# Startup of the first FFN phase: load order, first layer norm, tensor-engine order with filler matmuls, and the split of the expert-weight row loads

A Trainium2 kernel in raw Bass, reviewed for correctness before it was run.

## The reference

~~~python
import numpy as np
import jax
import jax.numpy as jnp
def _softmax(x, axis=-1):
    return jax.nn.softmax(x, axis=axis)
def _gelu(x):
    return jax.nn.gelu(x, approximate=True)
def _silu(x):
    return jax.nn.silu(x)
def _sigmoid(x):
    return jax.nn.sigmoid(x)
def _layernorm(x, axis=-1, eps=1e-05):
    m = jnp.mean(x, axis=axis, keepdims=True)
    v = jnp.var(x, axis=axis, keepdims=True)
    return (x - m) / jnp.sqrt(v + eps)
def _scatter_add(tgt, idx, src, axis=0):
    return tgt.at[idx].add(src)
def _segment_sum(src, seg, n):
    return jax.ops.segment_sum(src, seg, n)
kernel_name = 'mk_macaron_d1_jaxref_r8_12f43a'
def setup_inputs(seed: int=0):
    np.random.seed(seed)
    _w = jnp.asarray
    def _L0_attn_setup():
        import jax, jax.numpy as jnp
        import numpy as np
        def _rope_cos_sin(m, d, dtype=jnp.float32):
            i = jnp.arange(d // 2, dtype=dtype)
            theta = jnp.power(jnp.asarray(10000.0, dtype), -2.0 * (i - 1.0) / d)
            pos = jnp.arange(m, dtype=dtype)
            ang = pos[:, None] * theta[None, :]
            return (jnp.cos(ang), jnp.sin(ang))
        def _rotate(t, cos, sin):
            te = t[..., 0::2]
            to = t[..., 1::2]
            re = te * cos + to * sin
            ro = -te * sin + to * cos
            return jnp.stack((re, ro), axis=-1).reshape(t.shape)
        key = jax.random.key(seed)
        k1, k2, k3, k4 = jax.random.split(key, 4)
        b, m, d = (4, 256, 128)
        scale = 1.0 / np.sqrt(d)
        return {'x': jax.random.normal(k1, (b, m, d), dtype=jnp.float32), 'w_q': jax.random.normal(k2, (d, d), dtype=jnp.float32) * scale, 'w_k': jax.random.normal(k3, (d, d), dtype=jnp.float32) * scale, 'w_v': jax.random.normal(k4, (d, d), dtype=jnp.float32) * scale}
    _L0_attn_in = _L0_attn_setup()
    def _L0_ffn_setup():
        import jax, jax.numpy as jnp
        import numpy as np
        from jax import lax
        DIM = 128
        INTER = 64
        N_EXPERTS = 16
        TOPK = 4
        ROUTE_SCALE = 2.5
        VOCAB = 4000
        def _silu_and_mul(gu):
            gate, up = jnp.split(gu, 2, axis=-1)
            return jax.nn.silu(gate) * up
        key = jax.random.key(seed)
        ks = jax.random.split(key, 8)
        x = jax.random.normal(ks[0], (2, 64, DIM), dtype=jnp.float32)
        input_ids = jax.random.randint(ks[1], (2, 64), 0, VOCAB)
        s = 0.02
        gate_w = jax.random.normal(ks[2], (N_EXPERTS, DIM), dtype=jnp.float32) * s
        gate_b = jax.random.normal(ks[3], (N_EXPERTS,), dtype=jnp.float32) * s
        w13 = jax.random.normal(ks[4], (N_EXPERTS, 2 * INTER, DIM), dtype=jnp.float32) * s
        w2 = jax.random.normal(ks[5], (N_EXPERTS, DIM, INTER), dtype=jnp.float32) * s
        w13_s = jax.random.normal(ks[6], (2 * INTER, DIM), dtype=jnp.float32) * s
        w2_s = jax.random.normal(ks[7], (DIM, INTER), dtype=jnp.float32) * s
        return {'x': x, 'input_ids': input_ids, 'gate_w': gate_w, 'gate_b': gate_b, 'w13': w13, 'w2': w2, 'w13_s': w13_s, 'w2_s': w2_s}
    _L0_ffn_in = _L0_ffn_setup()
    _d = {'L0_attn_x': _L0_attn_in['x'], 'L0_attn_w_q': _L0_attn_in['w_q'], 'L0_attn_w_k': _L0_attn_in['w_k'], 'L0_attn_w_v': _L0_attn_in['w_v'], 'L0_ffn_input_ids': _L0_ffn_in['input_ids'], 'L0_ffn_gate_w': _L0_ffn_in['gate_w'], 'L0_ffn_gate_b': _L0_ffn_in['gate_b'], 'L0_ffn_w13': _L0_ffn_in['w13'], 'L0_ffn_w2': _L0_ffn_in['w2'], 'L0_ffn_w13_s': _L0_ffn_in['w13_s'], 'L0_ffn_w2_s': _L0_ffn_in['w2_s']}
    _x0 = _d['L0_attn_x']
    _d['L0_attn_x'] = jax.random.normal(jax.random.fold_in(jax.random.key(seed), 1), (8, 1024, 128), dtype=_x0.dtype)
    del _x0
    return _d
def reference(L0_attn_x, L0_attn_w_q, L0_attn_w_k, L0_attn_w_v, L0_ffn_input_ids, L0_ffn_gate_w, L0_ffn_gate_b, L0_ffn_w13, L0_ffn_w2, L0_ffn_w13_s, L0_ffn_w2_s):
    def _L0_attn_ref(x, w_q, w_k, w_v):
        import jax, jax.numpy as jnp
        import numpy as np
        def _rope_cos_sin(m, d, dtype=jnp.float32):
            i = jnp.arange(d // 2, dtype=dtype)
            theta = jnp.power(jnp.asarray(10000.0, dtype), -2.0 * (i - 1.0) / d)
            pos = jnp.arange(m, dtype=dtype)
            ang = pos[:, None] * theta[None, :]
            return (jnp.cos(ang), jnp.sin(ang))
        def _rotate(t, cos, sin):
            te = t[..., 0::2]
            to = t[..., 1::2]
            re = te * cos + to * sin
            ro = -te * sin + to * cos
            return jnp.stack((re, ro), axis=-1).reshape(t.shape)
        b, m, d = x.shape
        q = jnp.einsum('bmd,ed->bme', x, w_q)
        k = jnp.einsum('bmd,ed->bme', x, w_k)
        v = jnp.einsum('bmd,ed->bme', x, w_v)
        cos, sin = _rope_cos_sin(m, d, x.dtype)
        q_rot = _rotate(q, cos, sin)
        k_rot = _rotate(k, cos, sin)
        scores = jnp.einsum('bqd,bkd->bqk', q_rot, k_rot) / jnp.sqrt(jnp.asarray(d, x.dtype))
        causal = jnp.tril(jnp.ones((m, m), dtype=bool))
        scores = jnp.where(causal[None], scores, jnp.asarray(-jnp.inf, scores.dtype))
        attn = jax.nn.softmax(scores, axis=-1)
        return jnp.einsum('bqk,bkd->bqd', attn, v)
    def _L0_ffn_ref(x, input_ids, gate_w, gate_b, w13, w2, w13_s, w2_s):
        import jax, jax.numpy as jnp
        import numpy as np
        from jax import lax
        DIM = 128
        INTER = 64
        N_EXPERTS = 16
        TOPK = 4
        ROUTE_SCALE = 2.5
        VOCAB = 4000
        def _silu_and_mul(gu):
            gate, up = jnp.split(gu, 2, axis=-1)
            return jax.nn.silu(gate) * up
        B, S, D = x.shape
        xt = x.reshape(-1, D)
        T = xt.shape[0]
        scores = jax.nn.sigmoid(xt.astype(jnp.float32) @ gate_w.T)
        biased = scores + gate_b
        _, idx = lax.top_k(biased, TOPK)
        w = jnp.take_along_axis(scores, idx, axis=-1)
        w = w / jnp.sum(w, axis=-1, keepdims=True)
        w = w * ROUTE_SCALE
        comb = jnp.zeros((T, N_EXPERTS), jnp.float32)
        comb = comb.at[jnp.arange(T)[:, None], idx].add(w)
        comb = comb.astype(x.dtype)
        def expert_body(y, args):
            w13_e, w2_e, c_e = args
            h = _silu_and_mul(xt @ w13_e.T)
            return (y + c_e[:, None] * (h @ w2_e.T), None)
        y, _ = lax.scan(expert_body, jnp.zeros_like(xt), (w13, w2, comb.T))
        y = y + _silu_and_mul(xt @ w13_s.T) @ w2_s.T
        return y.astype(x.dtype).reshape(B, S, D)
    x = L0_attn_x
    x = x + 0.5 * _L0_ffn_ref(_layernorm(x, axis=-1), L0_ffn_input_ids, L0_ffn_gate_w, L0_ffn_gate_b, L0_ffn_w13, L0_ffn_w2, L0_ffn_w13_s, L0_ffn_w2_s)
    x = x + _L0_attn_ref(_layernorm(x, axis=-1), L0_attn_w_q, L0_attn_w_k, L0_attn_w_v)
    x = x + 0.5 * _L0_ffn_ref(_layernorm(x, axis=-1), L0_ffn_input_ids, L0_ffn_gate_w, L0_ffn_gate_b, L0_ffn_w13, L0_ffn_w2, L0_ffn_w13_s, L0_ffn_w2_s)
    return x
_drawn_inputs = setup_inputs
def setup_inputs(seed=0):
    import zlib
    import numpy as np
    out = dict(_drawn_inputs(seed))
    spreads = {}
    factors = {'L0_ffn_gate_w': 8.0,
     'L0_ffn_gate_b': 8.0,
     'L0_ffn_w13': 8.0,
     'L0_ffn_w2': 8.0,
     'L0_ffn_w13_s': 8.0,
     'L0_ffn_w2_s': 8.0}
    for name, (base, spread) in spreads.items():
        noise = np.random.default_rng([zlib.crc32(name.encode()), seed]).standard_normal(out[name].shape)
        drawn = base * np.exp(spread * noise) if base else spread * noise
        out[name] = jnp.asarray(drawn.astype(out[name].dtype))
    for name, factor in factors.items():
        out[name] = (out[name] * factor).astype(out[name].dtype)
    return out
~~~

## The kernel before

This version passed the check below.

Parts that the change does not touch are left out, as marked.

~~~python
from contextlib import ExitStack
import numpy as np
import concourse.bass as bass
from concourse import mybir
P = 128
B, M, D = 8, 1024, 128
INTER, NEXP, TOPK = 64, 16, 4
ROUTE_SCALE = 2.5
EPS = 1e-5
TILE = 512
NB = TILE // P
TILES = B * M // TILE
PAIRS = NEXP * INTER // P
UNITS = PAIRS + 1
QB = M // P
SCORE_SCALE = float(1.0 / np.sqrt(np.float32(D)))
MASKED = -3.0e38
SENTINEL, TAKEN = -3.0e38, 3.0e38
TINY = 1.0e-30
ROUTE = 13
PT_CHUNKS = 12
F32 = mybir.dt.float32
F32R = mybir.dt.float32r
ALU = mybir.AluOpType
ACT = mybir.ActivationFunctionType
AX_X = mybir.AxisListType.X
G_BANK, U_BANK, YT_BANK, Y_BANK, T_BANK = (0, 1), (2, 3), 4, (5, 6), 7
PT_BANK, O_BANK, M_BANK = 4, 6, (5, 7)
STEP_ITEMS = [[("xnT", 0), ("xnT", 1)], [("qkv", 0), ("qkv", 1), ("qkv", 2)], [("qkv", 3), ("qkv", 4), ("qkT", 0)],
              [("qkv", 5), ("qkT", 1)], [("qkv", 6), ("qkv", 7), ("probT", 4)],
              [("qkT", 2), ("probT", 5)], [("qkT", 3), ("probT", 6)], [("probT", 7)]]
SLOTS = [item for step in STEP_ITEMS for item in step]
ITEMS = [item for item in SLOTS if item[0] != "probT"]
TAIL_UNIT = 5
TAIL_ITEMS = ITEMS[:UNITS - TAIL_UNIT]
NEXT_ITEMS = ITEMS[UNITS - TAIL_UNIT:]
def m_bank(item, prologue=False):
    return M_BANK[(ITEMS if prologue else SLOTS).index(item) % 2]
def step_items(step):
    items = STEP_ITEMS[step]
    at = items.index(("probT", step)) if step >= NB else 1
    return items[:at], [item for item in items[at:] if item[0] != "probT"]
ROPE_BUFS = 4
LAG = 3
EARLY = 2
COMB_LOADS = 4
def macaron(nc, x, w13T, w2T, wqkvT, gwT, gate_b, ident_d, mask_d, cos_d, sin_d, comb_d, out):
    x_v = x.rearrange("b (n p) d -> p (b n) d", p=P)
    out_v = out.rearrange("b (n p) d -> p (b n) d", p=P)
    with ExitStack() as ctx:
        def sb(name, shape, dt=F32):
            return ctx.enter_context(nc.sbuf_tensor(name, shape, dt))
        def sem(name):
            return ctx.enter_context(nc.semaphore(name))
        bank = ctx.enter_context(nc.psum_tensor("bank", [P, 8, 512], F32))
        X = sb("X", [P, (B + 1) * QB, D])
# ... lines 57 to 121 left out
        parts, at = {}, 0
        for name, blocks in (("w13", 2 * UNITS - 1), ("w2", UNITS), ("wqkv", 3), ("mask", 1)):
            parts[name] = staged[:, at:at + blocks, :]
            at += blocks
        w13_f, w2_f = parts["w13"], parts["w2"]
        wqkv_f, mask_f = (parts[n].rearrange("p n c -> p (n c)") for n in ("wqkv", "mask"))
        x_loaded = [sem(f"x_loaded{n}") for n in range(3)]
        gate_loaded = sem("gate_loaded")
        w13_loaded = [sem(f"w13_loaded{n}") for n in range(2)]
        w2_loaded = sem("w2_loaded")
        attn_loaded = sem("attn_loaded")
        consts_set = sem("consts_set")
        gw_hi = sem("gw_hi")
        w13_hi = [sem(f"w13_hi{n}") for n in range(2)]
        w2_hi = sem("w2_hi")
        wqkv_hi = sem("wqkv_hi")
        consts_rounded = sem("consts_rounded")
        gw_split = sem("gw_split")
        w13_split = [sem(f"w13_split{n}") for n in range(2)]
        w2_split = sem("w2_split")
        wqkv_split = sem("wqkv_split")
# ... lines 143 to 153 left out
        gsilu_done = sem("gsilu_done")
        route_step = sem("route_step")
        combT_ready = sem("combT_ready")
        combT_done = sem("combT_done")
        gate_ready = sem("gate_ready")
        comb_written = sem("comb_written")
        comb_loaded = [sem(f"comb_loaded{n}") for n in range(COMB_LOADS)]
        up_ready = sem("up_ready")
        silu_done = sem("silu_done")
        weighted_done = sem("weighted_done")
        h_done = sem("h_done")
        h_hi_done = sem("h_hi_done")
        h_lo_done = sem("h_lo_done")
# ... lines 167 to 201 left out
        def ln_count(T):
            return T + 1 + ln_count.phase
        def ffn_phase(base):
            ln_count.phase = base // TILES
        block = ctx.enter_context(nc.Block())
        @block.sync
        def _(sp):
            def load(dst, src, s):
                sp.dma_start(dst, src).then_inc(s, 16)
            load(X[:, 0:NB, :], x_v[:, 0:NB, :], x_loaded[0])
            load(ident[:], ident_d, gate_loaded)
            load(gw_f[:], gwT, gate_loaded)
            load(gb[:], gate_b, gate_loaded)
            load(w13_f[:, early[0], :], w13T[:, early[0], :], w13_loaded[0])
            load(w13_f[:, early[1], :], w13T[:, early[1], :], w13_loaded[1])
            load(X[:, NB:3 * NB, :], x_v[:, NB:3 * NB, :], x_loaded[1])
            load(w2_f, w2T, w2_loaded)
            load(X[:, 3 * NB:B * QB, :], x_v[:, 3 * NB:, :], x_loaded[2])
            def comb_rows(T, q):
                sp.wait_ge(combT_done, T + 1)
                sp.dma_start(comb_d[q].rearrange("e (n t) -> (e n) t", n=NB), combT[q][:]).then_inc(comb_written, 16)
                sp.wait_ge(comb_written, 16 * (T + 1))
                src = comb_d[q].rearrange("(j a) t -> a j t", a=2)
                n = PAIRS // COMB_LOADS
                for g in range(COMB_LOADS):
                    for a in range(2):
                        sp.dma_start(comb_b[q][a * INTER:(a + 1) * INTER, n * g:n * (g + 1), :],
                                     src[a:a + 1, n * g:n * (g + 1), :].to_broadcast([INTER, n, TILE])
                                     ).then_inc(comb_loaded[g], 16)
            def store(t):
                sp.wait_ge(x_done, TILES + 1 + t)
                sp.dma_start(out_v[:, tile_blocks(t), :], X[:, tile_blocks(t), :]).then_inc(stored, 16)
            def ffn(base, stores):
                comb_rows(base, 0)
                if stores:
                    sp.wait_ge(scores_ready, B * QB)
                else:
                    load(wqkv_f, wqkvT, attn_loaded)
                    load(mask_f, mask_d, attn_loaded)
                    load(cos[:], cos_d, attn_loaded)
                    load(sin[:], sin_d, attn_loaded)
                comb_rows(base + 1, 1)
                with sp.Fori(0, TILES // 2 - 1) as k:
                    for q in range(2):
                        comb_rows(base + 2 * k + 2 + q, q)
                        if stores:
                            store(2 * k + q)
                if stores:
                    store(TILES - 2)
                    store(TILES - 1)
            ffn(0, False)
            sp.wait_ge(scores_ready, (B - 1) * QB)
            ffn(TILES, True)
            sp.wait_ge(stored, 16 * TILES)
        @block.gpsimd
        def _(pool):
            nc.gpsimd.memset(neg_half[:], -0.5).then_inc(consts_set, 1)
            nc.gpsimd.memset(neg_one[:], -1.0).then_inc(consts_set, 1)
            nc.gpsimd.memset(take[:], SENTINEL).then_inc(consts_set, 1)
            nc.gpsimd.memset(biased[:], SENTINEL).then_inc(consts_set, 1)
            nc.gpsimd.memset(comb[:], 0.0).then_inc(consts_set, 1)
            nc.gpsimd.memset(X[:, B * QB:, :], 0.0).then_inc(consts_set, 1)
            pool.wait_ge(consts_set, 2)
            def low_half(lo, f, hi, done):
                nc.gpsimd.tensor_tensor(lo, f, hi.bitcast(F32), ALU.subtract).then_inc(done, 1)
            def ffn_rstd(T):
                pool.wait_ge(var_done, ln_count(T))
                nc.gpsimd.tensor_tensor(neg_mean[:], mv[:, 0:NB, 0], neg_one[:], ALU.mult).then_inc(neg_mean_done, 1)
                nc.gpsimd.tensor_tensor(rstd[:, 0:NB], var_eps[:, 0:NB], neg_half[:, 0:NB],
                                        ALU.pow).then_inc(rstd_done, 1)
                pool.wait_ge(neg_mean_done, ln_count(T))
                pool.wait_ge(rstd_done, ln_count(T))
                nc.gpsimd.tensor_tensor(neg_shift[:], neg_mean[:], rstd[:, 0:NB], ALU.mult).then_inc(neg_shift_done, 1)
            def ffn_tile(T, q, last=False, base=TILES):
                for j in range(UNITS):
                    g, k = (q + j) % 2, j % 3
                    if j == 0:
                        wait(pool, h_lo_done, UNITS * T)
                    elif j == PAIRS:
                        pool.wait_ge(h_lo_done, UNITS * T + j)
                    pool.wait_ge(h_hi_done, UNITS * T + j + 1)
                    if j < PAIRS:
                        low_half(h_l[k][:], h[g], h_h[k][:], h_lo_done)
                    else:
                        low_half(h_h[k][INTER:P, :], h[g][0:INTER, :], h_h[k][0:INTER, :], h_lo_done)
                    if j == 2 and not last:
                        ffn_rstd(T + 2)
                    elif j == 2 and base == 0:
                        pool.wait_ge(xn_done, TILES + 1)
                        attn_rstd(0)
            def ffn(base):
                ffn_phase(base)
                ffn_rstd(base)
                ffn_rstd(base + 1)
                if base == 0:
                    pool.wait_ge(w13_hi[1], 1)
                    low_half(w13_l[:, early[1], :], w13_f[:, early[1], :], w13_h[:, early[1], :], w13_split[1])
                    pool.wait_ge(w2_hi, 1)
                    low_half(w2_l[:], w2_f, w2_h[:], w2_split)
                ffn_tile(base, 0)
                if base == 0:
                    pool.wait_ge(h_lo_done, UNITS)
                    pool.wait_ge(wqkv_hi, 1)
                    low_half(wqkv_l[:], wqkv_f, wqkv_h[:], wqkv_split)
                with pool.Fori(0, TILES // 2 - 1) as k:
                    ffn_tile(base + 2 * k + 1, 1)
                    ffn_tile(base + 2 * k + 2, 0)
                ffn_tile(base + TILES - 1, 1, True, base)
                pool.wait_ge(h_lo_done, UNITS * (base + TILES))
            def attn_rstd(b):
                pool.wait_ge(a_var_done, b + 1)
                nc.gpsimd.tensor_tensor(rstd[:], var_eps[:], neg_half[:], ALU.pow).then_inc(a_rstd_done, 1)
            def rope_sin(b, p, n):
                s = n % ROPE_BUFS
                pool.wait_ge(qkv_done, QB * b + n + 1)
                wait(pool, rot_done, QB * b + n - ROPE_BUFS + 1)
                src = qkv[p][:, n, 0:2 * D].rearrange("p (w i e) -> p w i e", w=2, e=2)[:, :, :, ::-1]
                nc.gpsimd.tensor_tensor(rope_s[s][:].rearrange("p w (i e) -> p w i e", e=2), src,
                                        sin[:, n, :, :].rearrange("p w (i e) -> p w i e", e=2),
                                        ALU.mult).then_inc(rope_s_done, 1)
            def attn_prep(b, p, first=False):
                for n in range(QB):
                    rope_sin(b, p, n)
                    if n == (NB + 1 if first else QB - 1):
                        attn_rstd(b + 1)
            ffn(0)
            pool.wait_ge(attn_loaded, 16 * 4)
            attn_prep(0, 0, True)
            with pool.Fori(0, B // 2 - 1) as k:
                attn_prep(2 * k + 1, 1)
                attn_prep(2 * k + 2, 0)
            attn_prep(B - 1, 1)
            ffn(TILES)
        @block.scalar
        def _(act):
            def copy(dst, src):
                return nc.scalar.activation(dst, src, ACT.Copy)
            def ffn_xn(T, Tx, n):
                if n == 0:
                    act.wait_ge(neg_shift_done, ln_count(T))
                    wait(act, xnT_ready, T)
                ins = nc.scalar.activation(xn[:, n, :], X[:, bass.ds(NB * Tx + n, 1), :].rearrange("p a d -> p (a d)"),
                                           ACT.Identity, bias=neg_shift[:, n:n + 1], scale=rstd[:, n:n + 1])
                if n == NB - 1:
                    ins.then_inc(xn_done, 1)
            def ffn_xh(T, q):
                act.wait_ge(xnT_ready, T + 1)
                copy(xh[q][:], bank[:, T_BANK, :]).then_inc(xh_done, 1)
            def ffn_gsilu(T):
                act.wait_ge(route_step, ROUTE * T + 3)
                nc.scalar.activation(gsilu, logit[:], ACT.Silu).then_inc(gsilu_done, 1)
            def ffn_combT(T, q):
                act.wait_ge(combT_ready, T + 1)
                wait(act, comb_written, 16 * (T - 1))
                copy(combT[q][:], bank[0:NEXP * NB, T_BANK, 0:P]).then_inc(combT_done, 1)
            def ffn_silu(T, q, j):
                g = (q + j) % 2
                act.wait_ge(gate_ready, UNITS * T + j + 1)
                if j < PAIRS:
                    nc.scalar.activation(bank[:, G_BANK[g], :], bank[:, G_BANK[g], :], ACT.Silu).then_inc(silu_done, 1)
                else:
                    wait(act, h_done, UNITS * T)
                    nc.scalar.activation(silu[0:INTER, :], bank[0:INTER, G_BANK[g], :], ACT.Silu).then_inc(silu_done, 1)
            def ffn_h_hi(T, q, j):
                rows = P if j < PAIRS else INTER
                act.wait_ge(h_done, UNITS * T + j + 1)
                wait(act, down_done, UNITS * T + j - 2)
                copy(h_h[j % 3][0:rows, :], h[(q + j) % 2][0:rows, :]).then_inc(h_hi_done, 1)
            def ffn_yT(T, q):
                act.wait_ge(down_done, UNITS * (T + 1))
                wait(act, y_ready, T)
                copy(yT, bank[:, Y_BANK[q], :]).then_inc(yT_done, 1)
            def ffn_tile(T, Tx, q, first, last, attn_next=False):
                for j in range(UNITS):
# ... lines 376 to 392 left out
            def ffn(base):
                start = base == 0
                if start:
                    ffn_phase(base)
                    act.wait_ge(gate_loaded, 16 * 3)
                    copy(gw_hl[:, 0:NEXP], gw_f[:]).then_inc(gw_hi, 1)
                    act.wait_ge(w13_loaded[0], 16)
                    copy(w13_h[:, early[0], :], w13_f[:, early[0], :]).then_inc(w13_hi[0], 1)
                    for n in range(NB):
                        ffn_xn(base, 0, n)
                    ffn_xh(base, 0)
                    act.wait_ge(w13_loaded[1], 16)
                    copy(w13_h[:, early[1], :], w13_f[:, early[1], :]).then_inc(w13_hi[1], 1)
                    ffn_gsilu(base)
                    for n in range(NB):
                        ffn_xn(base + 1, 1, n)
                    act.wait_ge(w2_loaded, 16)
                    copy(w2_h[:], w2_f).then_inc(w2_hi, 1)
                    ffn_combT(base, 0)
                ffn_tile(base, 0, 0, True, False)
                if start:
                    act.wait_ge(attn_loaded, 16 * 4)
                    copy(wqkv_h[:], wqkv_f).then_inc(wqkv_hi, 1)
                    copy(mask[:], mask_f).then_inc(consts_rounded, 1)
                    copy(ident_r[:], ident[:]).then_inc(consts_rounded, 1)
                with act.Fori(0, TILES // 2 - 1) as k:
                    ffn_tile(base + 2 * k + 1, 2 * k + 1, 1, False, False)
                    ffn_tile(base + 2 * k + 2, 2 * k + 2, 0, False, False)
                T = base + TILES - 1
# ... lines 422 to 427 left out
            def attn_item(item, b, p, prologue=False):
                kind, n = item
                m = m_bank(item, prologue)
                if kind == "xnT":
                    act.wait_ge(a_xnT_ready, 2 * b + n + 1)
                    copy(xh_half[n][:], bank[:, m, :]).then_inc(a_xh_done, 1)
                elif kind == "qkv":
                    act.wait_ge(qkv_ready, QB * b + n + 1)
                    copy(qkv[p][:, n, :], bank[:, m, 0:3 * D]).then_inc(qkv_done, 1)
                else:
                    act.wait_ge(qkT_ready, QB // 2 * b + n + 1)
                    copy(qkT_h[p][:, :, 2 * P * n:2 * P * (n + 1)],
                         bank[:, m, :].rearrange("p (w c) -> p w c", w=2)).then_inc(qkT_h_done, 1)
            def attn_exp(b, p, i):
                s, w = i % 2, (i + 1) * P
                act.wait_ge(negmax_done, QB * b + i + 1)
                if i >= 2:
                    act.wait_ge(probT_ready, PT_CHUNKS * b + chunk_index(i - 2, 1) + 1)
                else:
                    wait(act, probT_ready, PT_CHUNKS * (b - 1) + chunk_index(QB - 2 + i, 1) + 1)
                nc.scalar.activation(prob[s][:, 0:w],
                                     bank[:, 2 * s:2 * s + 2, :].rearrange("p a c -> p (a c)")[:, 0:w],
                                     ACT.Exp, bias=negmax[s][:],
                                     accum_out=rowsum[p][:, i:i + 1]).then_inc(exp_done, 1)
            def attn_probT(b, i, c, last):
                s, m = i % 2, chunk_index(i, c)
                blocks = min(4, i + 1 - 4 * c)
                act.wait_ge(probT_ready, PT_CHUNKS * b + m + 1)
                if c == 0 and i >= 2:
                    act.wait_ge(pv_ready, QB * b + i - 1)
                elif c == 0:
                    wait(act, pv_ready, QB * (b - 1) + QB - 1 + i)
                copy(probT[s][:, 4 * c:4 * c + blocks, :].rearrange("p a c -> p (a c)"),
                     bank[:, probT_bank(i, c, last), 0:blocks * P]).then_inc(probT_done, 1)
            def ffn_prep(i):
                T = TILES
                if i == 1:
                    ffn_phase(T)
                    act.wait_ge(a_xn_done, 2 * (B + 1))
                    for n in range(NB):
                        ffn_xn(T, 0, n)
# ... lines 469 to 507 left out
        def _(dve):
            def low_half(lo, f, hi, done):
                nc.vector.tensor_tensor(lo, f, hi.bitcast(F32), ALU.subtract).then_inc(done, 1)
            def ln_stats(blocks, first_block, done, at=0):
# ... lines 512 to 514 left out
            def ln_mean_var(blocks, count, mv_sem, var_sem):
# ... lines 516 to 518 left out
                dve.wait_ge(mv_sem, count)
                nc.vector.tensor_scalar_add(var_eps[:, 0:blocks], mv[:, 0:blocks, 1], EPS).then_inc(var_sem, 1)
            def ln_apply(blocks, first_block, done, at=0):
                for n in range(at, at + blocks):
                    ins = nc.vector.tensor_scalar(xn[:, n, :], X[:, bass.ds(first_block + n - at, 1), :].rearrange("p a d -> p (a d)"),
                                                  mv[:, n, 0:1], rstd[:, n:n + 1], ALU.subtract, ALU.mult)
                ins.then_inc(done, 1)
            def ffn_xl(T, q):
                dve.wait_ge(xh_done, T + 1)
                nc.vector.tensor_tensor(xl[q][:], bank[:, T_BANK, :], xh[q][:].bitcast(F32),
# ... lines 529 to 533 left out
            def ffn_away0(T):
                dve.wait_ge(route_step, ROUTE * T + 1)
                nc.vector.tensor_scalar(away0[:], logit0, 0.0, 4 * TINY, ALU.is_ge, ALU.mult).then_inc(route_step, 1)
            def ffn_logit(T):
                dve.wait_ge(route_step, ROUTE * T + 2)
# ... lines 539 to 542 left out
            def ffn_score(T):
                dve.wait_ge(gsilu_done, T + 1)
                dve.wait_ge(route_step, ROUTE * T + 4)
                nc.vector.tensor_tensor(score, gsilu, rlogit[:], ALU.mult).then_inc(route_step, 1)
            def ffn_bias(T):
                dve.wait_ge(route_step, ROUTE * T + 5)
# ... lines 549 to 566 left out
            def ffn_wsel(T):
                dve.wait_ge(route_step, ROUTE * T + 9)
                nc.vector.scalar_tensor_tensor(wsel, marked[:, :, 0:NEXP], TAKEN, score,
                                               ALU.is_equal, ALU.mult).then_inc(route_step, 1)
            def ffn_wsum(T):
                dve.wait_ge(route_step, ROUTE * T + 10)
# ... lines 573 to 576 left out
            def ffn_comb(T):
                dve.wait_ge(route_step, ROUTE * T + 12)
                wait(dve, combT_ready, T)
                nc.vector.scalar_tensor_tensor(comb[:, 0:NEXP, :].rearrange("p e n -> p n e"), wsel, ROUTE_SCALE,
                                               rsum[:].rearrange("p (n e) -> p n e", e=1).to_broadcast([P, NB, NEXP]),
                                               ALU.mult, ALU.mult).then_inc(route_step, 1)
            def ffn_weighted(T, q, j):
                dve.wait_ge(silu_done, UNITS * T + j + 1)
                dve.wait_ge(comb_loaded[j * COMB_LOADS // PAIRS], 32 * (T + 1))
                nc.vector.tensor_tensor(weighted[j % 2], bank[:, G_BANK[(q + j) % 2], :], comb_b[q][:, j, :], ALU.mult).then_inc(weighted_done, 1)
            def ffn_h(T, q, j):
                g = (q + j) % 2
                wait(dve, h_lo_done, UNITS * T + j - 1)
                if j < PAIRS:
                    dve.wait_ge(weighted_done, PAIRS * T + j + 1)
                    dve.wait_ge(up_ready, PAIRS * T + j + 1)
                    nc.vector.tensor_tensor(h[g], weighted[j % 2], bank[:, U_BANK[j % 2], :], ALU.mult).then_inc(h_done, 1)
                else:
                    dve.wait_ge(silu_done, UNITS * T + j + 1)
                    nc.vector.tensor_tensor(h[g][0:INTER, :], silu[0:INTER, :], bank[INTER:P, G_BANK[g], :],
                                            ALU.mult).then_inc(h_done, 1)
            def ffn_stats(T, Tx, n):
                ins = nc.vector.bn_stats(stats[:, n, :], X[:, bass.ds(NB * Tx + n, 1), :].rearrange("p a d -> p (a d)"))
                if n == NB - 1:
                    ins.then_inc(stats_done, 1)
            def ffn_stats_wait(T):
                dve.wait_ge(stats_done, ln_count(T))
            def ffn_mv(T):
                for n in range(NB):
                    ins = nc.vector.bn_aggr(mv[:, n, :], stats[:, n, :])
                ins.then_inc(mv_done, 1)
            def ffn_var(T):
                dve.wait_ge(mv_done, ln_count(T))
                nc.vector.tensor_scalar_add(var_eps[:, 0:NB], mv[:, 0:NB, 1], EPS).then_inc(var_done, 1)
            def residual(T, Tx):
                dve.wait_ge(y_ready, T + 1)
                xt = X[:, tile_blocks(Tx), :]
                nc.vector.scalar_tensor_tensor(xt, bank[:, YT_BANK, :].rearrange("p (n d) -> p n d", n=NB), 0.5, xt,
                                               ALU.mult, ALU.add).then_inc(x_done, 1)
            def ffn_tile(T, Tx, q, first, last, attn_next=False):
                N, L, Lx = T + 1, T + 2, Tx + 2
# ... lines 618 to 628 left out
                for n in range(NB):
                    ffn_stats(L, Lx, n)
                ffn_stats_wait(L)
                ffn_weighted(T, q, 0)
                ffn_mv(L)
# ... lines 634 to 664 left out
            def ffn_start():
                ffn_phase(0)
                dve.wait_ge(x_loaded[0], 16)
                for n in range(NB):
                    ffn_stats(0, 0, n)
                ffn_stats_wait(0)
                ffn_mv(0)
                ffn_var(0)
                dve.wait_ge(gw_hi, 1)
                low_half(gw_hl[:, NEXP:2 * NEXP], gw_f[:], gw_hl[:, 0:NEXP], gw_split)
                dve.wait_ge(w13_hi[0], 1)
                low_half(w13_l[:, early[0], :], w13_f[:, early[0], :], w13_h[:, early[0], :], w13_split[0])
                ffn_xl(0, 0)
                dve.wait_ge(x_loaded[1], 16)
                for n in range(NB):
                    ffn_stats(1, 1, n)
                ffn_logit0(0)
                ffn_stats_wait(1)
                ffn_away0(0)
                ffn_mv(1)
                ffn_logit(0)
                ffn_var(1)
                ffn_recip(0)
                dve.wait_ge(consts_set, 6)
                ffn_score(0)
                ffn_bias(0)
                ffn_top4(0)
                ffn_weights(0)
# ... lines 693 to 701 left out
                ffn_rsum(T)
                ffn_comb(T)
            def ffn(base):
                start = base == 0
                if start:
                    ffn_start()
                ffn_tile(base, 0, 0, True, False)
                if start:
                    dve.wait_ge(x_loaded[2], 16)
                with dve.Fori(0, TILES // 2 - 1) as k:
                    ffn_tile(base + 2 * k + 1, 2 * k + 1, 1, False, False)
                    ffn_tile(base + 2 * k + 2, 2 * k + 2, 0, False, False)
                ffn_tile(base + TILES - 1, TILES - 1, 1, False, True, start)
                if start:
                    attn_start_tail()
# ... lines 717 to 723 left out
            def attn_item(item, b, p, prologue=False):
# ... lines 725 to 730 left out
                elif kind == "qkv":
                    s = n % ROPE_BUFS
                    dve.wait_ge(qkv_done, QB * b + n + 1)
                    nc.vector.tensor_tensor(rope_c[s][:], qkv[p][:, n, 0:2 * D].rearrange("p (w d) -> p w d", w=2),
                                            cos[:, n, :, :], ALU.mult).then_inc(rope_c_done, 1)
                    if n >= 1:
                        rope_add(b, n - 1)
# ... lines 738 to 753 left out
            def attn_residual(b, p, i):
# ... lines 755 to 757 left out
                nc.vector.scalar_tensor_tensor(xb, bank[:, O_BANK, 0:D], rrow[p][:, i:i + 1], xb,
                                               ALU.mult, ALU.add).then_inc(attn_done, 1)
            def attn_stats(b):
                dve.wait_ge(a_stats_done, 2 * b + 2)
# ... lines 762 to 771 left out
            def ffn_prep(i):
                T = TILES
                if i == 0:
                    ffn_phase(T)
                    for n in range(NB):
                        ffn_stats(T, 0, n)
                    ffn_stats_wait(T)
                    ffn_mv(T)
                    ffn_var(T)
                elif i == 3:
                    ffn_xl(T, 0)
                    for n in range(NB):
                        ffn_stats(T + 1, 1, n)
                    ffn_stats_wait(T + 1)
                elif i == 4:
                    ffn_logit0(T)
# ... lines 788 to 803 left out
                    attn_ln(0, 2)
                elif 3 < j <= TAIL_UNIT:
                    attn_ln(0, j - 1)
                elif j > TAIL_UNIT:
                    attn_item(ITEMS[j - 1 - TAIL_UNIT], 0, 0, True)
            def attn_start_tail():
                dve.wait_ge(attn_loaded, 16 * 4)
                attn_item(TAIL_ITEMS[-2], 0, 0, True)
                attn_ln(1, 0)
                attn_item(TAIL_ITEMS[-1], 0, 0, True)
                attn_item(NEXT_ITEMS[0], 0, 0, True)
                attn_ln(1, 1)
                attn_stats(1)
# ... lines 817 to 856 left out
        def _(pe):
            def mm(dst, lhsT, rhs, start, stop):
                return nc.tensor.matmul(dst, lhsT, rhs, start=start, stop=stop)
            def mm3(dst, lh, ll, rh, rl, start=True, stop=True):
                mm(dst, lh, rh, start, False)
                mm(dst, lh, rl, False, False)
                return mm(dst, ll, rh, False, stop)
            def ffn_xnT(T):
                pe.wait_ge(xn_done, ln_count(T))
                wait(pe, combT_done, T)
                for n in range(NB):
                    ins = nc.tensor.transpose(bank[:, T_BANK, n * P:(n + 1) * P], xn[:, n, :], ident[:])
                ins.then_inc(xnT_ready, 1)
            def ffn_logits(T, q):
                pe.wait_ge(xl_done, T + 1)
                for n in range(NB):
# ... lines 873 to 875 left out
                ins.then_inc(logits_ready, 1)
            def ffn_combT(T):
                pe.wait_ge(route_step, ROUTE * (T + 1))
                nc.tensor.transpose(bank[:, T_BANK, 0:P], comb[:].rearrange("p e n -> p (e n)"),
                                    ident[:]).then_inc(combT_ready, 1)
            def ffn_y(T):
                pe.wait_ge(yT_done, T + 1)
                wait(pe, x_done, T)
                for n in range(NB):
                    ins = nc.tensor.transpose(bank[:, YT_BANK, n * P:(n + 1) * P], yT[:, n * P:(n + 1) * P], ident[:])
                ins.then_inc(y_ready, 1)
            def ffn_up(T, q, j, T_next):
                g, c = (q + j) % 2, j % 2
                if j == 1:
                    wait(pe, h_done, UNITS * T)
                elif j == 0:
                    wait(pe, weighted_done, PAIRS * T)
                else:
                    pe.wait_ge(weighted_done, PAIRS * T + j - 1)
                mm3(bank[:, G_BANK[g], :], w13_h[:, 2 * j, :], w13_l[:, 2 * j, :], xh[q][:], xl[q][:]).then_inc(gate_ready, 1)
                if j == 1 and T_next is not None:
                    ffn_logits(T_next, 1 - q)
                if j < PAIRS:
                    if j >= 2:
                        pe.wait_ge(h_done, UNITS * T + j - 1)
                    else:
                        wait(pe, h_done, UNITS * (T - 1) + PAIRS - 1 + j)
                    mm3(bank[:, U_BANK[c], :], w13_h[:, 2 * j + 1, :], w13_l[:, 2 * j + 1, :],
                        xh[q][:], xl[q][:]).then_inc(up_ready, 1)
            def ffn_down(T, q, j):
# ... lines 906 to 913 left out
                else:
                    mm(Y, w2_h[:, j, :], h_h[k][:], False, False)
                    ins = mm(Y, w2_l[:, j, :], h_h[k][:], False, True)
                ins.then_inc(down_done, 1)
            def ffn_tile(T, q, first, last, start, attn_next=False):
                if not start and not last:
                    ffn_xnT(T + 1)
                for j in range(UNITS):
                    if start and j == EARLY:
                        pe.wait_ge(w13_split[1], 1)
                        pe.wait_ge(w2_split, 1)
                    ffn_up(T, q, j, None if last else T + 1)
                    if start and j == 0:
                        ffn_combT(T)
                        ffn_xnT(T + 1)
                    if j == 5 and not last:
                        ffn_combT(T + 1)
                    if j >= LAG:
                        ffn_down(T, q, j - LAG)
                    elif not first:
                        ffn_down(T - 1, 1 - q, UNITS - LAG + j)
                    if attn_next and j >= TAIL_UNIT:
                        attn_item(ITEMS[j - TAIL_UNIT], 0, 0, True)
                    if j == 4 and not first:
                        ffn_y(T - 1)
            def ffn(base):
                start = base == 0
                if start:
                    ffn_phase(base)
                    pe.wait_ge(gate_loaded, 16 * 3)
                    ffn_xnT(base)
                    pe.wait_ge(gw_split, 1)
                    ffn_logits(base, 0)
                    pe.wait_ge(w13_split[0], 1)
                ffn_tile(base, 0, True, False, start)
                with pe.Fori(0, TILES // 2 - 1) as k:
                    ffn_tile(base + 2 * k + 1, 1, False, False, False)
                    ffn_tile(base + 2 * k + 2, 0, False, False, False)
                T = base + TILES - 1
                if start:
# ... lines 954 to 1011 left out
            def attn_probT(b, i, c, last):
# ... lines 1013 to 1015 left out
                if c == 0:
                    wait(pe, probT_done, PT_CHUNKS * (b if i else b - 1) + chunk_index((i - 1) % QB, 0) + 1)
                elif last:
                    if i > NB:
# ... lines 1020 to 1041 left out
            def ffn_prep(i):
                T = TILES
# ... lines 1044 to 1083 left out
                attn_batch(2 * k + 2, 0, False, False)
            attn_batch(B - 1, 1, False, True)
            attn_pv(B - 1, 1, QB - 1)
            ffn(TILES)
def probT_bank(i, c, last):
    return PT_BANK if c == 0 else M_BANK[0] if last else m_bank(("probT", i))
def chunk_index(i, c):
    c = min(c, i // 4)
    return i if i < 4 else 4 + 2 * (i - 4) + c
def rope_tables():
    f = np.float32
    i = np.arange(D // 2, dtype=f)
    theta = np.power(f(10000.0), (f(-2.0) * (i - f(1.0)) / f(D)).astype(f)).astype(f)
    ang = (np.arange(M, dtype=f)[:, None] * theta[None, :]).astype(f).astype(np.float64)
    c = np.repeat(np.cos(ang).astype(f), 2, axis=1)
    s = np.repeat(np.sin(ang).astype(f), 2, axis=1)
    s[:, 1::2] *= -1
    scale = np.array([SCORE_SCALE, 1.0])[:, None]
    return [(t.reshape(QB, P, 1, D).astype(np.float64) * scale).astype(f).transpose(1, 0, 2, 3) for t in (c, s)]
def kernel(**inputs):
# ... lines 1104 to 1115 left out
    arrays = {
        "x": a["L0_attn_x"], "w13T": w13T, "w2T": w2T, "wqkvT": wqkvT, "gwT": a["L0_ffn_gate_w"].T,
        "gate_b": np.tile(a["L0_ffn_gate_b"].reshape(1, NEXP), (P, 1)),
# ... lines 1119 to 1122 left out
    args = [nc.dram_tensor(k, v.shape, mybir.dt.from_np(v.dtype), kind="ExternalInput").ap() for k, v in arrays.items()]
    args.append(nc.dram_tensor("comb_rows", (2, NEXP, TILE), F32, kind="Internal").ap())
    args.append(nc.dram_tensor("out_x", (B, M, D), F32, kind="ExternalOutput").ap())
# ... lines 1126 to 1129 left out
~~~

## The change

The change shortens the start of the kernel. The first tile's layer norm is applied on the vector engine as soon as `rstd` exists, the low half of the first expert weights moves to GpSimd, and input loads are split so that early consumers wait for less. The tensor engine runs the first `EARLY` up-projections before the first routing transpose and fills its idle gaps with matmuls on a zeroed block, which keep its clock up. The routing-row broadcasts are cut into pieces of 1, 1, 2 and 4 pairs so that the first pairs can start earlier, and the rope tables load later on their own semaphore.

~~~diff
--- before.py
+++ after.py
@@ -42,9 +42,10 @@
     return items[:at], [item for item in items[at:] if item[0] != "probT"]
 ROPE_BUFS = 4
 LAG = 3
 EARLY = 2
-COMB_LOADS = 4
+COMB_PAIRS = (0, 1), (1, 2), (2, 4), (4, PAIRS)
+WARM = 16, 6, 5, 3
 def macaron(nc, x, w13T, w2T, wqkvT, gwT, gate_b, ident_d, mask_d, cos_d, sin_d, comb_d, out):
     x_v = x.rearrange("b (n p) d -> p (b n) d", p=P)
     out_v = out.rearrange("b (n p) d -> p (b n) d", p=P)
     with ExitStack() as ctx:
@@ -124,13 +125,15 @@
             parts[name] = staged[:, at:at + blocks, :]
             at += blocks
         w13_f, w2_f = parts["w13"], parts["w2"]
         wqkv_f, mask_f = (parts[n].rearrange("p n c -> p (n c)") for n in ("wqkv", "mask"))
-        x_loaded = [sem(f"x_loaded{n}") for n in range(3)]
+        x_loaded = [sem(f"x_loaded{n}") for n in range(5)]
         gate_loaded = sem("gate_loaded")
         w13_loaded = [sem(f"w13_loaded{n}") for n in range(2)]
         w2_loaded = sem("w2_loaded")
         attn_loaded = sem("attn_loaded")
+        rope_loaded = sem("rope_loaded")
+        zeros_set = sem("zeros_set")
         consts_set = sem("consts_set")
         gw_hi = sem("gw_hi")
         w13_hi = [sem(f"w13_hi{n}") for n in range(2)]
         w2_hi = sem("w2_hi")
@@ -156,9 +159,9 @@
         combT_ready = sem("combT_ready")
         combT_done = sem("combT_done")
         gate_ready = sem("gate_ready")
         comb_written = sem("comb_written")
-        comb_loaded = [sem(f"comb_loaded{n}") for n in range(COMB_LOADS)]
+        comb_loaded = [sem(f"comb_loaded{n}") for n in range(len(COMB_PAIRS))]
         up_ready = sem("up_ready")
         silu_done = sem("silu_done")
         weighted_done = sem("weighted_done")
         h_done = sem("h_done")
@@ -212,22 +215,22 @@
             load(ident[:], ident_d, gate_loaded)
             load(gw_f[:], gwT, gate_loaded)
             load(gb[:], gate_b, gate_loaded)
             load(w13_f[:, early[0], :], w13T[:, early[0], :], w13_loaded[0])
+            load(X[:, NB:2 * NB, :], x_v[:, NB:2 * NB, :], x_loaded[1])
             load(w13_f[:, early[1], :], w13T[:, early[1], :], w13_loaded[1])
-            load(X[:, NB:3 * NB, :], x_v[:, NB:3 * NB, :], x_loaded[1])
             load(w2_f, w2T, w2_loaded)
-            load(X[:, 3 * NB:B * QB, :], x_v[:, 3 * NB:, :], x_loaded[2])
+            load(X[:, 2 * NB:3 * NB, :], x_v[:, 2 * NB:3 * NB, :], x_loaded[2])
+            load(X[:, 3 * NB:5 * NB, :], x_v[:, 3 * NB:5 * NB, :], x_loaded[3])
             def comb_rows(T, q):
                 sp.wait_ge(combT_done, T + 1)
                 sp.dma_start(comb_d[q].rearrange("e (n t) -> (e n) t", n=NB), combT[q][:]).then_inc(comb_written, 16)
                 sp.wait_ge(comb_written, 16 * (T + 1))
                 src = comb_d[q].rearrange("(j a) t -> a j t", a=2)
-                n = PAIRS // COMB_LOADS
-                for g in range(COMB_LOADS):
+                for g, (j0, j1) in enumerate(COMB_PAIRS):
                     for a in range(2):
-                        sp.dma_start(comb_b[q][a * INTER:(a + 1) * INTER, n * g:n * (g + 1), :],
-                                     src[a:a + 1, n * g:n * (g + 1), :].to_broadcast([INTER, n, TILE])
+                        sp.dma_start(comb_b[q][a * INTER:(a + 1) * INTER, j0:j1, :],
+                                     src[a:a + 1, j0:j1, :].to_broadcast([INTER, j1 - j0, TILE])
                                      ).then_inc(comb_loaded[g], 16)
             def store(t):
                 sp.wait_ge(x_done, TILES + 1 + t)
                 sp.dma_start(out_v[:, tile_blocks(t), :], X[:, tile_blocks(t), :]).then_inc(stored, 16)
@@ -237,11 +240,13 @@
                     sp.wait_ge(scores_ready, B * QB)
                 else:
                     load(wqkv_f, wqkvT, attn_loaded)
                     load(mask_f, mask_d, attn_loaded)
-                    load(cos[:], cos_d, attn_loaded)
-                    load(sin[:], sin_d, attn_loaded)
+                    load(X[:, 5 * NB:B * QB, :], x_v[:, 5 * NB:, :], x_loaded[4])
                 comb_rows(base + 1, 1)
+                if not stores:
+                    load(cos[:], cos_d, rope_loaded)
+                    load(sin[:], sin_d, rope_loaded)
                 with sp.Fori(0, TILES // 2 - 1) as k:
                     for q in range(2):
                         comb_rows(base + 2 * k + 2 + q, q)
                         if stores:
@@ -254,22 +259,26 @@
             ffn(TILES, True)
             sp.wait_ge(stored, 16 * TILES)
         @block.gpsimd
         def _(pool):
+            nc.gpsimd.memset(X[:, B * QB, :], 0.0).then_inc(zeros_set, 1)
             nc.gpsimd.memset(neg_half[:], -0.5).then_inc(consts_set, 1)
             nc.gpsimd.memset(neg_one[:], -1.0).then_inc(consts_set, 1)
             nc.gpsimd.memset(take[:], SENTINEL).then_inc(consts_set, 1)
             nc.gpsimd.memset(biased[:], SENTINEL).then_inc(consts_set, 1)
             nc.gpsimd.memset(comb[:], 0.0).then_inc(consts_set, 1)
-            nc.gpsimd.memset(X[:, B * QB:, :], 0.0).then_inc(consts_set, 1)
+            nc.gpsimd.memset(X[:, B * QB + 1:, :], 0.0).then_inc(consts_set, 1)
             pool.wait_ge(consts_set, 2)
             def low_half(lo, f, hi, done):
                 nc.gpsimd.tensor_tensor(lo, f, hi.bitcast(F32), ALU.subtract).then_inc(done, 1)
-            def ffn_rstd(T):
+            def ffn_rstd(T, mean_first=True):
                 pool.wait_ge(var_done, ln_count(T))
-                nc.gpsimd.tensor_tensor(neg_mean[:], mv[:, 0:NB, 0], neg_one[:], ALU.mult).then_inc(neg_mean_done, 1)
+                if mean_first:
+                    nc.gpsimd.tensor_tensor(neg_mean[:], mv[:, 0:NB, 0], neg_one[:], ALU.mult).then_inc(neg_mean_done, 1)
                 nc.gpsimd.tensor_tensor(rstd[:, 0:NB], var_eps[:, 0:NB], neg_half[:, 0:NB],
                                         ALU.pow).then_inc(rstd_done, 1)
+                if not mean_first:
+                    nc.gpsimd.tensor_tensor(neg_mean[:], mv[:, 0:NB, 0], neg_one[:], ALU.mult).then_inc(neg_mean_done, 1)
                 pool.wait_ge(neg_mean_done, ln_count(T))
                 pool.wait_ge(rstd_done, ln_count(T))
                 nc.gpsimd.tensor_tensor(neg_shift[:], neg_mean[:], rstd[:, 0:NB], ALU.mult).then_inc(neg_shift_done, 1)
             def ffn_tile(T, q, last=False, base=TILES):
@@ -290,9 +299,13 @@
                         pool.wait_ge(xn_done, TILES + 1)
                         attn_rstd(0)
             def ffn(base):
                 ffn_phase(base)
-                ffn_rstd(base)
+                ffn_rstd(base, base > 0)
+                if base == 0:
+                    pool.wait_ge(w13_hi[0], 1)
+                    low_half(w13_l[:, early[0], :], w13_f[:, early[0], :], w13_h[:, early[0], :], w13_split[0])
+                    pool.wait_ge(xn_done, 1)
                 ffn_rstd(base + 1)
                 if base == 0:
                     pool.wait_ge(w13_hi[1], 1)
                     low_half(w13_l[:, early[1], :], w13_f[:, early[1], :], w13_h[:, early[1], :], w13_split[1])
@@ -324,9 +337,9 @@
                     rope_sin(b, p, n)
                     if n == (NB + 1 if first else QB - 1):
                         attn_rstd(b + 1)
             ffn(0)
-            pool.wait_ge(attn_loaded, 16 * 4)
+            pool.wait_ge(rope_loaded, 16 * 2)
             attn_prep(0, 0, True)
             with pool.Fori(0, B // 2 - 1) as k:
                 attn_prep(2 * k + 1, 1)
                 attn_prep(2 * k + 2, 0)
@@ -397,10 +410,8 @@
                     act.wait_ge(gate_loaded, 16 * 3)
                     copy(gw_hl[:, 0:NEXP], gw_f[:]).then_inc(gw_hi, 1)
                     act.wait_ge(w13_loaded[0], 16)
                     copy(w13_h[:, early[0], :], w13_f[:, early[0], :]).then_inc(w13_hi[0], 1)
-                    for n in range(NB):
-                        ffn_xn(base, 0, n)
                     ffn_xh(base, 0)
                     act.wait_ge(w13_loaded[1], 16)
                     copy(w13_h[:, early[1], :], w13_f[:, early[1], :]).then_inc(w13_hi[1], 1)
                     ffn_gsilu(base)
@@ -410,9 +421,9 @@
                     copy(w2_h[:], w2_f).then_inc(w2_hi, 1)
                     ffn_combT(base, 0)
                 ffn_tile(base, 0, 0, True, False)
                 if start:
-                    act.wait_ge(attn_loaded, 16 * 4)
+                    act.wait_ge(attn_loaded, 16 * 2)
                     copy(wqkv_h[:], wqkv_f).then_inc(wqkv_hi, 1)
                     copy(mask[:], mask_f).then_inc(consts_rounded, 1)
                     copy(ident_r[:], ident[:]).then_inc(consts_rounded, 1)
                 with act.Fori(0, TILES // 2 - 1) as k:
@@ -581,9 +592,9 @@
                                                rsum[:].rearrange("p (n e) -> p n e", e=1).to_broadcast([P, NB, NEXP]),
                                                ALU.mult, ALU.mult).then_inc(route_step, 1)
             def ffn_weighted(T, q, j):
                 dve.wait_ge(silu_done, UNITS * T + j + 1)
-                dve.wait_ge(comb_loaded[j * COMB_LOADS // PAIRS], 32 * (T + 1))
+                dve.wait_ge(comb_loaded[comb_load(j)], 32 * (T + 1))
                 nc.vector.tensor_tensor(weighted[j % 2], bank[:, G_BANK[(q + j) % 2], :], comb_b[q][:, j, :], ALU.mult).then_inc(weighted_done, 1)
             def ffn_h(T, q, j):
                 g = (q + j) % 2
                 wait(dve, h_lo_done, UNITS * T + j - 1)
@@ -671,20 +682,22 @@
                 ffn_mv(0)
                 ffn_var(0)
                 dve.wait_ge(gw_hi, 1)
                 low_half(gw_hl[:, NEXP:2 * NEXP], gw_f[:], gw_hl[:, 0:NEXP], gw_split)
-                dve.wait_ge(w13_hi[0], 1)
-                low_half(w13_l[:, early[0], :], w13_f[:, early[0], :], w13_h[:, early[0], :], w13_split[0])
-                ffn_xl(0, 0)
+                dve.wait_ge(rstd_done, 1)
+                ln_apply(NB, 0, xn_done)
                 dve.wait_ge(x_loaded[1], 16)
                 for n in range(NB):
                     ffn_stats(1, 1, n)
+                ffn_stats_wait(1)
+                dve.wait_ge(xn_done, 1)
+                dve.wait_ge(neg_mean_done, 1)
+                ffn_mv(1)
+                ffn_var(1)
+                ffn_xl(0, 0)
                 ffn_logit0(0)
-                ffn_stats_wait(1)
                 ffn_away0(0)
-                ffn_mv(1)
                 ffn_logit(0)
-                ffn_var(1)
                 ffn_recip(0)
                 dve.wait_ge(consts_set, 6)
                 ffn_score(0)
                 ffn_bias(0)
@@ -704,11 +717,13 @@
             def ffn(base):
                 start = base == 0
                 if start:
                     ffn_start()
+                    dve.wait_ge(x_loaded[2], 16)
                 ffn_tile(base, 0, 0, True, False)
                 if start:
-                    dve.wait_ge(x_loaded[2], 16)
+                    dve.wait_ge(x_loaded[3], 16)
+                    dve.wait_ge(x_loaded[4], 16)
                 with dve.Fori(0, TILES // 2 - 1) as k:
                     ffn_tile(base + 2 * k + 1, 2 * k + 1, 1, False, False)
                     ffn_tile(base + 2 * k + 2, 2 * k + 2, 0, False, False)
                 ffn_tile(base + TILES - 1, TILES - 1, 1, False, True, start)
@@ -806,9 +821,9 @@
                     attn_ln(0, j - 1)
                 elif j > TAIL_UNIT:
                     attn_item(ITEMS[j - 1 - TAIL_UNIT], 0, 0, True)
             def attn_start_tail():
-                dve.wait_ge(attn_loaded, 16 * 4)
+                dve.wait_ge(rope_loaded, 16 * 2)
                 attn_item(TAIL_ITEMS[-2], 0, 0, True)
                 attn_ln(1, 0)
                 attn_item(TAIL_ITEMS[-1], 0, 0, True)
                 attn_item(NEXT_ITEMS[0], 0, 0, True)
@@ -860,8 +875,11 @@
             def mm3(dst, lh, ll, rh, rl, start=True, stop=True):
                 mm(dst, lh, rh, start, False)
                 mm(dst, lh, rl, False, False)
                 return mm(dst, ll, rh, False, stop)
+            def warm(n):
+                for _ in range(n):
+                    mm(bank[:, Y_BANK[1], 0:P], X[:, B * QB, :], X[:, B * QB, :], True, True)
             def ffn_xnT(T):
                 pe.wait_ge(xn_done, ln_count(T))
                 wait(pe, combT_done, T)
                 for n in range(NB):
@@ -883,8 +901,25 @@
                 wait(pe, x_done, T)
                 for n in range(NB):
                     ins = nc.tensor.transpose(bank[:, YT_BANK, n * P:(n + 1) * P], yT[:, n * P:(n + 1) * P], ident[:])
                 ins.then_inc(y_ready, 1)
+            def ffn_start():
+                ffn_phase(0)
+                pe.wait_ge(zeros_set, 1)
+                warm(WARM[0])
+                pe.wait_ge(gate_loaded, 16 * 3)
+                ffn_xnT(0)
+                pe.wait_ge(gw_split, 1)
+                ffn_logits(0, 0)
+                pe.wait_ge(w13_split[0], 1)
+                for j in range(EARLY):
+                    ffn_up(0, 0, j, None)
+                warm(WARM[1])
+                ffn_combT(0)
+                ffn_xnT(1)
+                warm(WARM[2])
+                ffn_logits(1, 1)
+                warm(WARM[3])
             def ffn_up(T, q, j, T_next):
                 g, c = (q + j) % 2, j % 2
                 if j == 1:
                     wait(pe, h_done, UNITS * T)
@@ -921,12 +956,10 @@
                 for j in range(UNITS):
                     if start and j == EARLY:
                         pe.wait_ge(w13_split[1], 1)
                         pe.wait_ge(w2_split, 1)
-                    ffn_up(T, q, j, None if last else T + 1)
-                    if start and j == 0:
-                        ffn_combT(T)
-                        ffn_xnT(T + 1)
+                    if not start or j >= EARLY:
+                        ffn_up(T, q, j, None if last else T + 1)
                     if j == 5 and not last:
                         ffn_combT(T + 1)
                     if j >= LAG:
                         ffn_down(T, q, j - LAG)
@@ -938,14 +971,9 @@
                         ffn_y(T - 1)
             def ffn(base):
                 start = base == 0
                 if start:
-                    ffn_phase(base)
-                    pe.wait_ge(gate_loaded, 16 * 3)
-                    ffn_xnT(base)
-                    pe.wait_ge(gw_split, 1)
-                    ffn_logits(base, 0)
-                    pe.wait_ge(w13_split[0], 1)
+                    ffn_start()
                 ffn_tile(base, 0, True, False, start)
                 with pe.Fori(0, TILES // 2 - 1) as k:
                     ffn_tile(base + 2 * k + 1, 1, False, False, False)
                     ffn_tile(base + 2 * k + 2, 0, False, False, False)
@@ -1086,8 +1114,10 @@
             attn_pv(B - 1, 1, QB - 1)
             ffn(TILES)
 def probT_bank(i, c, last):
     return PT_BANK if c == 0 else M_BANK[0] if last else m_bank(("probT", i))
+def comb_load(j):
+    return sum(j >= j1 for _, j1 in COMB_PAIRS)
 def chunk_index(i, c):
     c = min(c, i // 4)
     return i if i < 4 else 4 + 2 * (i - 4) + c
 def rope_tables():
~~~

## The check

The check is the build for the chip, then a run in the instruction-level simulator with its race detector on. The run must end, and the outputs must be finite and agree with the reference within bounds. The ways it can end:

A. it passes
B. a data race: two accesses to the same memory (SBUF, PSUM or DRAM) that nothing orders, a PSUM bank conflict among them
C. a semaphore race: a wait that different increments can meet, or an increment or clear that is not ordered with a wait and can change what the wait sees
D. deadlock or hang: instructions wait on each other for ever, whether the build finds the cycle, the simulator stops, or the run times out
E. NaN or inf turns up in an output or on the way
F. wrong values: finite, but they differ from the reference by more than the check allows
G. a read of memory that was never written or still holds another tile's data, or an access out of bounds
H. the build refuses the kernel: no space, an operand or instruction that the hardware rules do not allow, or a check of the builder such as low-precision accumulation
I. the chip stops the program with an error

## The review, before the run

**Start-up cycle (deadlock).** The new order was followed on every engine.
- DVE: `var_done`=1, then `rstd_done`≥1, `ln_apply`, `xn_done`=1. It then waits on `x_loaded[1]` and `neg_mean_done`≥1, reaches `var_done`=2, and calls `ffn_xl(0, 0)`.
- Pool: `rstd`(0), `neg_mean`, `neg_shift`, then `w13_hi[0]`, which ACT gives before any PE dependency, then `xn_done`≥1 and `var_done`≥2.
- ACT: `xh`(0) needs only `xnT_ready`≥1.
- PE: `ffn_xnT(0)`, logits, `w13_split[0]`, up(0) and up(1), whose `h_done`/`weighted_done` targets are zero or negative. Then `ffn_combT(0)`, `ffn_xnT(1)` (`xn_done`≥2, `combT_done`≥1) and logits(1).

Previously PE stopped at logits(1) with gate(1) issued and U(1) not. Now both are issued earlier, so ACT and DVE have no less to work with. The tile loop skips `ffn_up` for j<2 and repeats nothing. No cycle was found.

**`xn_done` has two incrementers.** DVE makes it 1. ACT's increment to 2 needs `neg_shift_done`≥2, which Pool reaches only after `pool.wait_ge(xn_done, 1)` and `var_done`≥2. PE's wait for 1 precedes `xnT_ready`, which ACT also awaits. No wait can be met by the wrong increment, and the total stays `TILES + 1` for phase one.

**Reuse of LN buffers.**
- `rstd`: DVE reads tile 0's copy; Pool overwrites it after `xn_done`≥1.
- `mv`: Pool's negation and DVE's `ln_apply` both finish before `ffn_mv(1)`, by the two added DVE waits.
- `var_eps`: rewritten after `rstd_done`≥1.
- `xn`: ACT's tile 1 write waits for `xnT_ready`≥1.

**Least trusted place.** `neg_shift` of tile 0 has no consumer now, because ACT's `ffn_xn(base, 0, n)` is gone. Its instruction reads `neg_mean` and `rstd`. Pool overwrites both in `ffn_rstd(base + 1)`, and nothing waits for `neg_shift_done`≥1 first. This is a write after a read, on one engine. The operands are [128, 4] on the same partitions. The Trainium skill's GPSIMD page says each core takes its next instruction after finishing its own share, so these accesses stay in order. Only a detector that ignores same-engine order would object. DVE's own `dve.wait_ge(xn_done, 1)` before `ffn_mv(1)` shows some caution about this class of hazard, so some risk remains.

**Zero block and warm matmuls.** `X[:, B * QB, :]` is memset under `zeros_set`, and PE waits for it. `consts_set` still receives six increments. DVE reads that block much later, for the dummy tile, after chains that pass through PE. The warm output is bank 6, which nobody else uses until tile 1's down-projection; the warm groups are closed with start and stop both true.

**Comb loads.** `comb_load` maps j=0,1,2,3,4..7 to 0,1,2,2,3,3,3,3, which matches `COMB_PAIRS`. Each semaphore gets 2×16=32 per tile, against a wait of 32·(T+1). The last group is now awaited at j=4 instead of 6, so overlap with the next tile's increments is no worse. The one-pair slices are [64,1,512] on both sides.

**Loads.**
- X ranges 0–4, 4–8, 8–12, 12–20 and 20–64 cover all 64 blocks.
- Tile 0 computes statistics for tile 2, and `x_loaded[2]` is awaited first; 3 and 4 are awaited before the loop.
- `attn_loaded` now totals 32, and ACT waits for 32.
- `rope_loaded` totals 32, and DVE and Pool wait for it before the first use of `cos` and `sin`. All visible old waits for 64 were changed.

**Low half of w13.** Pool reads `w13_f` after `w13_hi[0]`, which is ordered after its DMA. PE waits for `w13_split[0]` before up(0). Blocks 0–3 suffice for j=0 and 1.

**Numerics.** For tile 0, (x−mean)·rstd replaces scale and bias, which is at least as accurate.

A 0.68, B 0.16, C 0.05, D 0.05, E 0.01, F 0.02, G 0.01, H 0.02, I 0.00
Forecast: A

## The result

The version failed with a data race.

~~~text
RaceCondition: Single-core race (core 0)
WRITE(neg_mean) without proper synchronization with prior op READ(neg_mean) which is Pool instruction #15, but this WRITE is only synchronized with Pool instructions through #14.
Prior Instruction I-245 :  PL TensorTensor wait:S[rstd_done]>=1 out=[dt.float32@neg_shift_set:[[4, 128], [1, 4]]] in=[dt.float32@neg_mean_set:[[4, 128], [1, 4]], dt.float32@rstd_set:[[8, 128], [1, 4]]] op=AluOpType.mult  update:S[neg_shift_done]++1
Current Instruction I-250 :  PL TensorTensor wait:S[var_done]>=2 out=[dt.float32@neg_mean_set:[[4, 128], [1, 4]]] in=[dt.float32@mv_set:[[16, 128], [2, 4]], dt.float32@neg_one_set:[[4, 128], [1, 4]]] op=AluOpType.mult  update:S[neg_mean_done]++1
~~~

## The repair

A later version passed the same check. Against the failing version:

~~~diff
--- before.py
+++ after.py
@@ -299,18 +299,19 @@
                         pool.wait_ge(xn_done, TILES + 1)
                         attn_rstd(0)
             def ffn(base):
                 ffn_phase(base)
                 ffn_rstd(base, base > 0)
                 if base == 0:
                     pool.wait_ge(w13_hi[0], 1)
                     low_half(w13_l[:, early[0], :], w13_f[:, early[0], :], w13_h[:, early[0], :], w13_split[0])
                     pool.wait_ge(xn_done, 1)
+                    pool.wait_ge(neg_shift_done, 1)
                 ffn_rstd(base + 1)
                 if base == 0:
                     pool.wait_ge(w13_hi[1], 1)
                     low_half(w13_l[:, early[1], :], w13_f[:, early[1], :], w13_h[:, early[1], :], w13_split[1])
                     pool.wait_ge(w2_hi, 1)
                     low_half(w2_l[:], w2_f, w2_h[:], w2_split)
                 ffn_tile(base, 0)
                 if base == 0:
                     pool.wait_ge(h_lo_done, UNITS)
~~~

## Why

**The fault.** The change removed the only reader of tile 0's `neg_shift`, and with it the only path that ordered the instruction producing `neg_shift` before the next use of its inputs.

In `ffn_rstd(0)` Pool ends with `nc.gpsimd.tensor_tensor(neg_shift[:], neg_mean[:], rstd[:, 0:NB], ALU.mult).then_inc(neg_shift_done, 1)`. That is the tool's I-245, the read of `neg_mean`. In `ffn_rstd(base + 1)`, `ln_count(1)` is 2 with phase 0. The instruction waiting for `var_done` ≥ 2 and writing `neg_mean` is therefore tile 1's negation, the tool's I-250.

**Before the change the read was covered.** ACT's `ffn_xn(base, 0, n)` waited on `neg_shift_done` ≥ 1 and raised `xn_done`. PE transposed and raised `xnT_ready`, ACT raised `xh_done`, and DVE's `ffn_xl(0, 0)` waited for that. Only later did DVE call `ffn_var(1)`, which makes `var_done` 2. Pool's wait on `var_done` thus carried the completion of `neg_shift` back to Pool.

**After the change nothing waits for that value.** `xn_done`=1 comes from DVE's `ln_apply`, which depends on `rstd_done` ≥ 1. DVE also waits `neg_mean_done` ≥ 1 before `ffn_mv(1)`. Both counts are raised by Pool instructions that precede I-245. Pool's added `pool.wait_ge(xn_done, 1)` adds only the same knowledge. So I-250 knows Pool's progress up to a point before I-245, which fits "only synchronized with Pool instructions through #14" against a read at #15. For these two Pool instructions the detector does not accept program order as completion.

Moving `ffn_var(1)` ahead of `ffn_xl(0, 0)` is not decisive. The longer chain through `ffn_xl` would now start at DVE's `xn_done`, which still says nothing about `neg_shift`. Nor is the `mean_first` reordering the cause, since `neg_shift` follows both operations in either order.

**The repair.** The single line `pool.wait_ge(neg_shift_done, 1)` stands before `ffn_rstd(base + 1)`. Only I-245 can raise the semaphore to 1, so the wait proves that I-245 has completed. Two overlaps are ordered at once: the overwrite of `neg_mean` and the overwrite of `rstd[:, 0:NB]` (also read by I-245). It is a true ordering by completion, not a way of hiding the report. It cannot hang, because the increment belongs to an earlier Pool instruction whose own waits are already needed.

It is needed only for the first tile of phase one. ACT's `ffn_xn` for tile 1 still waits on `neg_shift_done`, as does the call for the first tile of phase two in `ffn_prep`. The rest of the change is untouched, and the later version passed with it.

**What is not settled.** The tool's message names one race. Whether it would also have reported `rstd` is not run. Which Pool instruction is #14 is not shown.

## On a chip

Probably only the checker objects: the GPSIMD page of the Trainium skill says a core begins its next Pool instruction once its own share of the last one is done, and warns of stale data only where a different core wrote the partitions. Here all operands cover the same 128 partitions, so each core touches only its own. No chip run is shown.

## The review in hindsight

The review found the exact place. It wrote that "nothing waits for `neg_shift_done`≥1 first" and named the write after read on `neg_mean` and `rstd`. It then forecast A and gave B 0.16.

The wrong step was "so these accesses stay in order. Only a detector that ignores same-engine order would object." That reasoned about the chip's cores, while the check is the simulator's race detector. It took as likelier, without checking, that the detector credits program order on one engine.

The code argued otherwise before any run. `ffn_rstd` itself waits on Pool's own `neg_mean_done` and `rstd_done` before `neg_shift`, over the same partitions. The kernel also adds `dve.wait_ge(xn_done, 1)` before `ffn_mv(1)`, where DVE overwrites the `mv` that its own `ln_apply` read: a write after read on one engine, the same kind of hazard. The review cited that line as "some caution" instead of as evidence of the rule in force.

Tracing the earlier version's path through ACT, PE and `ffn_xl(0, 0)` to `var_done`=2 would have shown that the old version never relied on same-engine order here.

## What to carry to other kernels

When a consumer moves to another engine, list every semaphore the old consumer waited on. Such a wait may have been the only thing ordering the producer's buffers for reuse, even where the produced value is now dead. Here the race detector asked for a completion wait between two accesses on one engine, Pool, and the hazard was a write after read. So treat a semaphore that is still incremented but no longer awaited at some count as a place to look.
